# A change to a kernel

A Trainium2 kernel in Tile. Each change is traced through the code before it is run; then its result is given, and at the end why.

## The inputs

From the reference program:

~~~python
kernel_name = 'mk_decoder_postln_d2_seqx_r4_93d3ae'
~~~

The reference program's inputs, by name, type and shape:

~~~text
x: float32 [4, 512, 256]
ctx_1024: float32 [4, 512, 256]
mask_BxSxS2_bk1: bool [4, 512, 512]
L0_attn_fwd_in_proj_w: float32 [1024, 256]
L0_attn_fwd_conv_w: float32 [512, 4]
L0_attn_fwd_conv_b: float32 [512]
L0_attn_fwd_x_proj_w: float32 [48, 512]
L0_attn_fwd_dt_proj_w: float32 [512, 16]
L0_attn_fwd_dt_proj_b: float32 [512]
L0_attn_fwd_A_log: float32 [512, 16]
L0_attn_fwd_D: float32 [512]
L0_attn_fwd_out_proj_w: float32 [256, 512]
L0_attn_bwd_in_proj_w: float32 [1024, 256]
L0_attn_bwd_conv_w: float32 [512, 4]
L0_attn_bwd_conv_b: float32 [512]
L0_attn_bwd_x_proj_w: float32 [48, 512]
L0_attn_bwd_dt_proj_w: float32 [512, 16]
L0_attn_bwd_dt_proj_b: float32 [512]
L0_attn_bwd_A_log: float32 [512, 16]
L0_attn_bwd_D: float32 [512]
L0_attn_bwd_out_proj_w: float32 [256, 512]
L0_attn_ln_gamma: float32 [256]
L0_attn_ln_beta: float32 [256]
L0_xattn_w_q: float32 [16, 256, 64]
L0_xattn_w_k: float32 [16, 256, 64]
L0_xattn_w_v: float32 [16, 256, 64]
L0_xattn_w_o: float32 [1024, 256]
L0_xattn_b_o: float32 [256]
L0_xattn_gamma: float32 [256]
L0_xattn_beta: float32 [256]
L0_ffn_shared_up: float32 [1, 256, 1024]
L0_ffn_shared_down: float32 [1, 1024, 256]
L0_ffn_routed_up: float32 [8, 256, 1024]
L0_ffn_routed_down: float32 [8, 1024, 256]
L0_ffn_router_w: float32 [256, 8]
L1_attn_Wq: float32 [256, 256]
L1_attn_bq: float32 [256]
L1_attn_Wk: float32 [256, 256]
L1_attn_bk: float32 [256]
L1_attn_Wv: float32 [256, 256]
L1_attn_bv: float32 [256]
L1_attn_Wo: float32 [256, 256]
L1_attn_bo: float32 [256]
L1_attn_Wq_lsr: float32 [16, 16, 32]
L1_attn_Wk_lsr: float32 [16, 16, 32]
L1_xattn_W_Q: float32 [16, 256, 16]
L1_xattn_W_K: float32 [16, 256, 16]
L1_xattn_W_V: float32 [16, 256, 16]
L1_xattn_g_w: float32 [256, 256]
L1_xattn_g_b: float32 [256]
L1_xattn_out_w: float32 [256, 256]
L1_xattn_out_b: float32 [256]
L1_ffn_t_emb: float32 [4, 256]
L1_ffn_sw1: float32 [256, 512]
L1_ffn_sb1: float32 [512]
L1_ffn_sw3: float32 [256, 512]
L1_ffn_sb3: float32 [512]
L1_ffn_sw2: float32 [512, 256]
L1_ffn_sb2: float32 [256]
L1_ffn_w1: float32 [8, 256, 256]
L1_ffn_b1: float32 [8, 256]
L1_ffn_w2: float32 [8, 256, 256]
L1_ffn_b2: float32 [8, 256]
~~~

## The kernel

This version passes the check below. Parts that the changes do not touch are left out, as marked.

~~~python
from contextlib import ExitStack
import numpy as np
import concourse.bass as bass
import concourse.tile as tile
from concourse import mybir
from concourse._compat import with_exitstack
F32 = mybir.dt.float32
R32 = mybir.dt.float32r
U8 = mybir.dt.uint8
BF = mybir.dt.bfloat16
U32 = mybir.dt.uint32
I32 = mybir.dt.int32
# ... lines 13 to 16 left out
B, S, D = 4, 512, 256
NT = B * S
P = 128
TB = S // P
# ... lines 21 to 23 left out
NE = 8
# ... lines 25 to 52 left out
def layernorm4(nc, k, y, out, name):
    mv = k.small.tile([P, TB, 2], F32, name="ln_mv")
    for i in range(TB):
        st = k.small.tile([P, 6], F32, name="ln_st")
        nc.vector.bn_stats(st, y[:, i, :])
        nc.vector.bn_aggr(mv[:, i, :], st)
    r = rstd_of(nc, k.small, mv[:, :, 1], TB, k.nhalf, EPS, "ln", k)
    for i in range(TB):
        nc.vector.tensor_scalar(out[:, i, :], y[:, i, :], mv[:, i, 0:1], r[:, i : i + 1], ALU.subtract, ALU.mult)
def to_T(nc, k, x, name, pool, psum, tag, bufs=None, psum_bufs={}, tag_=None):
    xT = pool.tile([P, D // P, S], F32, name=name, tag=tag_ or name, bufs=bufs)
    for c in range(D // P):
        ps = psum.tile([P, S], F32, name=name + "_ps", tag=tag, **psum_bufs)
        for i in range(TB):
            nc.tensor.transpose(ps[:, i * P : (i + 1) * P], x[:, i, c * P : (c + 1) * P], k.ident)
        if c % 2:
            nc.scalar.copy(xT[:, c, :], ps)
# ... lines 70 to 89 left out
def mamba_pre(nc, tc, k, a, b, di, m, big, med, ps, dram):
# ... lines 91 to 94 left out
    src = a["xT"] if di == 0 else a["xTr"]
    nc.sync.dma_start(out=m.xT, in_=src[:, b, :].rearrange("(c p) t -> p c t", p=P))
# ... lines 97 to 119 left out
    nc.scalar.copy(dlb, pd)
# ... lines 121 to 127 left out
    nc.scalar.copy(m.C, pt)
# ... lines 129 to 146 left out
def mamba_scan(nc, tc, k, a, di, m, big, med, ps):
# ... lines 148 to 156 left out
    for n in range(NST + 1):
# ... lines 158 to 161 left out
        for c in range(4):
# ... lines 163 to 174 left out
            if len(late) > 1 or n == NST and c == 3:
                add(*late.pop(0))
# ... lines 177 to 223 left out
def softmax_rows(nc, k, sp, n, bias, scale, smp, small, name, z, bufs=3):
    sm = smp.tile([P, 512], F32, name=name + "_sm", bufs=bufs)
    mx = small.tile([P, 1], F32, name=name + "_mx")
    nc.vector.tensor_tensor_reduce(sm[:, 0:n], sp, bias, -scale, 3.0e38, ALU.add, ALU.min, accum_out=mx)
    nc.scalar.activation(sm[:, 0:n], sm[:, 0:n], AF.Exp, bias=mx, scale=-1.0, accum_out=z)
    return sm
# ... lines 230 to 233 left out
def xattn_keys(nc, k, a, kv, wp, med, ps):
    wk, wv = load_w(nc, wp, a["x_wk"], "x_wk"), load_w(nc, wp, a["x_wv"], "x_wv")
    for b in range(B):
        ctxT = med.tile([P, 2, S], F32, name="x_ctxT")
        nc.sync.dma_start(out=ctxT, in_=a["ctxT"][:, b, :].rearrange("(c p) t -> p c t", p=P))
        for c in range(8):
            pk = ps.tile([P, S], F32, name="x_pk", tag="kv")
# ... lines 241 to 243 left out
            nc.scalar.copy(hi, pk)
# ... lines 245 to 247 left out
            for n, t in enumerate((hi, lo)):
                nc.sync.dma_start(out=kv.k[n, b, c], in_=t.bitcast(F32))
        for i in range(TB):
            v = med.tile([P, 2, S], F32, name="x_vw")
            for c in range(2):
                pv = ps.tile([P, S], F32, name="x_pv", tag="kv")
                for kk in range(2):
                    nc.tensor.matmul(pv, lhsT=ctxT[:, kk, i * P : (i + 1) * P], rhs=wv[:, kk, c * S : (c + 1) * S], start=kk == 0, stop=kk == 1)
                nc.scalar.copy(v[:, c, :], pv)
                yield
            nc.sync.dma_start(out=kv.v[b, i], in_=v.rearrange("p c n -> p (c n)"))
def xattn(nc, tc, k, a, b, kv, xin, big, med, ps, xout):
# ... lines 260 to 264 left out
    cnt = k.small.tile([P, TB], F32, name="x_cnt")
# ... lines 266 to 275 left out
    def values(hg):
        v = big.tile([P, TB, D], F32, name="x_v", bufs=2)
        nc.sync.dma_start(out=v, in_=kv.v[b, :, :, hg * D : (hg + 1) * D].rearrange("i p n -> p i n"))
        return v
    def queries(pair, dst):
# ... lines 281 to 285 left out
        nc.scalar.copy(hi, pq)
# ... lines 287 to 298 left out
    def keys(pair):
        st = []
        for e in range(2):
            t = med.tile([P, S], R32, name="x_sk", bufs=4)
            for half in range(2):
                nc.sync.dma_start(out=t.bitcast(F32)[64 * half : 64 * half + 64, :], in_=kv.k[0, b, pair, 64 * e : 64 * e + 64, :])
            st.append(t)
        lo = med.tile([P, S], R32, name="x_kl", bufs=2)
        nc.sync.dma_start(out=lo.bitcast(F32), in_=kv.k[1, b, pair])
# ... lines 308 to 314 left out
    def settle(pair, z, pa, oT):
        h2 = pair % 2
        nc.vector.reciprocal(z, z)
        nc.vector.tensor_tensor(z, z, bc(cnt, 2, 2), ALU.add)
        kv.mark = z[0:1, 0, 0:1]
        zr = med.tile([P, TB, 2, 64], F32, name="x_zr")
        nc.scalar.copy(zr, z.unsqueeze(3).to_broadcast([P, TB, 2, 64]))
        pz = ps.tile([P, S], F32, name="x_pz", tag="xtp", bufs=2)
        for i in range(TB):
            nc.tensor.transpose(pz[:, i * P : (i + 1) * P], zr[:, i, :, :].rearrange("p h d -> p (h d)"), k.ident)
        zT = med.tile([P, S], F32, name="x_zT", tag="x_zr")
        nc.scalar.copy(zT, pz)
        yield
        nc.vector.tensor_tensor(oT[:, h2, :], pa, zT, ALU.mult)
        if h2:
            wo = wt["x_wo"]
            yield
            yield
            for j in range(2):
                po = ps.tile([P, 2, D], F32, name="x_po", tag="xtp", bufs=2)
                for i in range(2):
                    t0 = (2 * j + i) * P
                    for hh in range(2):
                        nc.tensor.matmul(po[:, i, :], lhsT=oT[:, hh, t0 : t0 + P], rhs=wo[:, hh, :], start=hh == 0, stop=hh == 1)
                nc.vector.tensor_tensor(cb[:, 2 * j : 2 * j + 2, :], po, cb[:, 2 * j : 2 * j + 2, :], ALU.add)
                yield
# ... lines 341 to 343 left out
    for pair in range(8):
# ... lines 345 to 352 left out
        pa = ps.tile([P, S], F32, name="x_pa", tag="xpa", bufs=1)
        z = k.small.tile([P, TB, 2], F32, name="x_z")
        ex, pts = {}, {}
        def score(i, e):
            sp = ps.tile([P, S], F32, name="x_sp", tag="xps", bufs=2)
            r = slice(64 * e, 64 * e + 64)
            qs = cur["q"][e][:, i * P : (i + 1) * P]
            nc.tensor.matmul(sp, lhsT=qs, rhs=cur["k"][e], start=True, stop=False)
            nc.tensor.matmul(sp, lhsT=qs[r, :], rhs=cur["kl"][r, :], start=False, stop=True)
            ex[i, e] = softmax_rows(nc, k, sp, S, mb[:, i, :], 0.125, med, k.small, "x", z[:, i, e : e + 1])
        def turn(i, e):
            tp = ps.tile([P, TB, P], F32, name="x_tp", tag="xtp", bufs=2)
            for j in range(TB):
                nc.tensor.transpose(tp[:, j, :], ex[i, e][:, j * P : (j + 1) * P], k.ident)
            pts[i, e] = med.tile([P, TB, P], F32, name="x_pT", bufs=4)
            nc.scalar.copy(pts[i, e], tp)
        def mix(i):
            for j in range(TB):
                for e in range(2):
                    c0 = h2 * P + e * 64
                    nc.tensor.matmul(pa[e * 64 : e * 64 + 64, i * P : (i + 1) * P], lhsT=v[:, j, c0 : c0 + 64], rhs=pts[i, e][:, j, :], start=j == 0, stop=j == TB - 1, tile_position=(0, e * 64), skip_group_check=True)
        for i in range(TB + 2):
            for e in range(2):
                if i < TB:
                    score(i, e)
                if 1 <= i <= TB:
                    turn(i - 1, e)
# ... lines 380 to 388 left out
            if i >= 2:
                mix(i - 2)
        pend = settle(pair, z, pa, oT)
# ... lines 392 to 395 left out
    mv = k.small.tile([P, TB, 2], F32, name="ln_mv")
    for i in range(TB):
        st = k.small.tile([P, 6], F32, name="ln_st")
        nc.vector.bn_stats(st, cb[:, i, :])
        nc.vector.bn_aggr(mv[:, i, :], st)
    sd = k.small.tile([P, TB], F32, name="x_sd")
    nc.gpsimd.tensor_scalar(sd, mv[:, :, 1], float(D) / (D - 1), None, ALU.mult)
    s2 = k.small.tile([P, TB], F32, name="x_s2")
# ... lines 404 to 406 left out
    z = cb if xout is None else xout
# ... lines 408 to 413 left out
    kv.out = z
def route(nc, k, lg, keep, pool, ps):
# ... lines 416 to 448 left out
    end = pool.tile([P, NE], F32, name="rt_end")
    nc.vector.tensor_tensor_scan(end, k.ones[:, 0:NE], nt, 0.0, ALU.mult, ALU.add)
    st = pool.tile([P, NE], F32, name="rt_st")
    nc.vector.tensor_tensor(st, end, nt, ALU.subtract)
# ... lines 453 to 464 left out
    nc.vector.tensor_tensor(te, bc(end, NTILE, 1), bc(k.iota8[:, 0:NTILE], NE, 2), ALU.is_le)
# ... lines 466 to 471 left out
def ffn_start(nc, k, a, m, wp, shp, xs, x2d):
# ... lines 473 to 476 left out
    m.sup = shp.tile([P, 2, 1024], F32, name="f_sup", tag="w0")
    m.sdn = shp.tile([P, 8, D], F32, name="f_sdn", tag="w1")
def ffn_up(nc, a, m, e, mark):
    t, n = ((m.sup, a["f_sup"]), (m.sdn, a["f_sdn"]))[e] if e < 2 else (m.wu[:, e - 2, :, :], a["f_rup"][e - 2])
    nc.gpsimd.tensor_copy(t[0:1, 0, 0:1], mark)
    nc.sync.dma_start(out=t, in_=n.rearrange("(c p) n -> p c n", p=P))
def ffn(nc, tc, k, a, accd, xs, xrt, yrt, m, wp, keep, med, ps):
# ... lines 484 to 493 left out
    for b in range(B):
        xT = to_T(nc, k, xs[b], "f_xT", med, ps, "fpt", bufs=4, tag_="f_hr")
        pg = ps.tile([P, TB, NE], F32, name="f_pg", tag="fpd")
        for i in range(TB):
            for kk in range(2):
                nc.tensor.matmul(pg[:, i, :], lhsT=xT[:, kk, i * P : (i + 1) * P], rhs=wr[:, kk, :], start=kk == 0, stop=kk == 1)
        nc.vector.tensor_copy(lg[:, b * TB : (b + 1) * TB, :], pg)
# ... lines 501 to 519 left out
    sc = []
    for j in range(NTB):
        for s in range(2):
            g = nc.gpsimd.indirect_dma_start(out=xrt, out_offset=bass.IndirectOffsetOnAxis(ap=m.slot[:, s, j : j + 1], axis=0), in_=xs[j // TB][:, j % TB, :], in_offset=None)
            for o in sc:
                tc.declare_no_dep(g.ins, o, reason="slots are distinct")
            sc.append(g.ins)
# ... lines 527 to 553 left out
    def turn(h):
        hT = med.tile([P, 8, P], F32, name="f_hT", bufs=2)
        for f in range(2):
            ph = ps.tile([P, TB, P], F32, name="f_ph", tag="fht", bufs=2)
            for c in range(4):
                nc.tensor.transpose(ph[:, c, :], h[:, f, c * P : (c + 1) * P], k.ident)
            if f:
                nc.scalar.copy(hT[:, 4 * f : 4 * f + 4, :], ph)
            else:
                nc.vector.tensor_copy(hT[:, 4 * f : 4 * f + 4, :], ph)
        return hT
# ... lines 565 to 574 left out
    for j in range(NTILE):
        hT = turn(h)
# ... lines 577 to 584 left out
def ffn_gather(nc, k, m, accd, yrt, xs, pool):
    for b in range(B):
# ... lines 587 to 615 left out
def attn_weights(nc, k, pool, a):
    w = pool.tile([P, 4, 2, D], F32, name="a_w", tag="w0")
    for i, n in enumerate("qkvo"):
        nc.sync.dma_start(out=w[:, i, :, :], in_=a["a_w" + n].rearrange("(c p) n -> p c n", p=P))
        setattr(k, "a_w" + n, w[:, i, :, :])
    r = pool.tile([P, 1540], F32, name="a_r", tag="w1")
    k.lsr = [r[:, 512 * i : 512 * i + 512].rearrange("p (c n) -> p c n", c=4) for i in range(2)]
    k.a_bv, k.a_bo = r[:, 1024:1280], r[:, 1280:1536]
    k.a_bq, k.a_bk = r[:, 1536:1538], r[:, 1538:1540]
    nc.gpsimd.memset(r[:, 0:1024], 0.0)
    for t, n in zip(k.lsr, ("a_lq", "a_lk")):
        for h in range(NH):
            c, i = h // 8 * 2 + h % 2, h % 8 // 2
            nc.sync.dma_start(out=t[(h % 8) * 16 : (h % 8) * 16 + 16, c, i * 32 : i * 32 + 32], in_=a[n][h])
    for t, n in ((k.a_bv, "a_bv"), (k.a_bo, "a_bo")):
        nc.scalar.dma_start(out=t, in_=a[n].partition_broadcast(P))
    for t, n in ((k.a_bq, "a_bq"), (k.a_bk, "a_bk")):
        nc.sync.dma_start(out=t, in_=a[n].rearrange("(c p) -> p c", p=P))
# ... lines 634 to 647 left out
    k.w2 = pool.tile([P, 8, 2, D], F32, name="g_w2")
    nc.sync.dma_start(out=k.w2, in_=a["g_w2"].rearrange("e (c p) n -> p e c n", p=P))
    nc.vector.tensor_scalar(k.w2, k.w2, 0.25, None, ALU.mult)
    k.gb1 = pool.tile([P, 8, 2], F32, name="g_gb1")
    nc.sync.dma_start(out=k.gb1, in_=a["g_b1"].rearrange("e (c p) -> p e c", p=P))
    k.bias2 = pool.tile([P, 8, D], F32, name="g_bias2")
def glu_bias(nc, k, pool, a):
    b2 = pool.tile([P, 8, D], F32, name="g_b2", bufs=1)
    nc.scalar.dma_start(out=b2, in_=a["g_b2"].partition_broadcast(P))
    for r in range(8):
        ea, eb = (3 * r) % 8, (3 * r + 7) % 8
        nc.gpsimd.tensor_tensor(k.bias2[:, r, :], b2[:, ea, :], b2[:, eb, :], ALU.add)
    nc.vector.tensor_scalar(k.g_b2s, k.g_b2s, 2.0, None, ALU.mult)
    nc.gpsimd.tensor_tensor(k.bias2, k.bias2, bc(k.g_b2s, 8, 1), ALU.add)
    nc.vector.tensor_scalar(k.bias2, k.bias2, 0.25, None, ALU.mult)
def fill_vpad(nc, vp, i, src, bias):
    sv = src.rearrange("p (g e d) -> p g e d", g=8, e=2)
    for e in range(2):
        dst = vp[:, i, :, e, e * 16 : e * 16 + 16]
        if bias is None:
            nc.scalar.copy(dst, sv[:, :, e, :])
        else:
            bv = bias.rearrange("p (g e d) -> p g e d", g=8, e=2)
            nc.vector.tensor_tensor(dst, sv[:, :, e, :], bv[:, :, e, :], ALU.add)
def l1_project(nc, tc, k, x, m, med, ps, dram):
    m.xT = to_T(nc, k, x, "a_xT", med, ps, m.tag, bufs=1)
    yield
    m.d = []
    qTs = []
    for wt, bt, nm in ((k.a_wq, k.a_bq, "q"), (k.a_wk, k.a_bk, "k")):
        qT = med.tile([P, 2, S], F32, name="a_T" + nm, bufs=1)
        qTs.append(qT)
        for c in range(2):
            pq = ps.tile([P, S], F32, name="a_pq", tag=m.tag)
            for kk in range(2):
                nc.tensor.matmul(pq, lhsT=wt[:, kk, c * P : (c + 1) * P], rhs=m.xT[:, kk, :], start=kk == 0, stop=kk == 1)
            nc.scalar.activation(qT[:, c, :], pq, AF.Identity, bias=bt[:, c : c + 1])
            yield
        m.d.append(dram.tile([2, NH, 32, S], F32, name="a_d" + nm))
    for c in range(4):
        for side in range(2):
            pq = ps.tile([P, S], F32, name="a_pq", tag=m.tag)
            nc.tensor.matmul(pq, lhsT=k.lsr[side][:, c, :], rhs=qTs[side][:, c // 2, :], start=True, stop=True)
            hi = med.tile([P, S], R32, name="a_hi", bufs=2)
            nc.scalar.copy(hi, pq)
            lo = med.tile([P, S], R32, name="a_lo", bufs=2)
            nc.vector.tensor_tensor(lo, pq, hi.bitcast(F32), ALU.subtract)
            for n, t in enumerate((hi, lo)):
                nc.sync.dma_start(out=m.d[side][n, 4 * c : 4 * c + 4, :, :].rearrange("r p t -> (r p) t"), in_=t.bitcast(F32))
            yield
def l1_stacks(nc, m, c4, big):
    st = []
    for side, parts in enumerate(((0, 1, 0), (0, 0, 1))):
        t = big.tile([96, 4, S], R32, name="a_s" + "qk"[side], bufs=3)
        for n, part in enumerate(parts):
            nc.sync.dma_start(out=t.bitcast(F32)[32 * n : 32 * n + 32, :, :], in_=m.d[side][part, 4 * c4 : 4 * c4 + 4, :, :].rearrange("r p t -> p r t"))
        st.append(t)
    return st
def l1_values(nc, k, m, ps):
    for j in range(2):
        pv = ps.tile([P, 2, D], F32, name="a_pv", tag=m.tag)
        for i in range(2):
            t0 = (2 * j + i) * P
            for kk in range(2):
                nc.tensor.matmul(pv[:, i, :], lhsT=m.xT[:, kk, t0 : t0 + P], rhs=k.a_wv[:, kk, :], start=kk == 0, stop=kk == 1)
            fill_vpad(nc, m.v, 2 * j + i, pv[:, i, :], k.a_bv)
        yield
def l1_out(nc, k, m, x, ps):
    nc.gpsimd.tensor_tensor(x, x, bc(k.a_bo, TB, 1), ALU.add)
    yield
    for j in range(2):
        two = slice(2 * j, 2 * j + 2)
        po = ps.tile([P, 2, D], F32, name="a_po", tag="pre")
        for i in range(2):
            t0 = (2 * j + i) * P
            for c in range(2):
                nc.tensor.matmul(po[:, i, :], lhsT=m.oT[:, c, t0 : t0 + P], rhs=k.a_wo[:, c, :], start=c == 0, stop=c == 1)
        nc.vector.tensor_tensor(x[:, two, :], po, x[:, two, :], ALU.add)
        yield
    layernorm4(nc, k, x, x, "a_ln")
# ... lines 728 to 762 stand in the diff
        zr = med.tile([P, TB, 8, 16], F32, name="a_zr", bufs=1)
        nc.gpsimd.tensor_copy(zr, zs.unsqueeze(3).to_broadcast([P, TB, 8, 16]))
        pz = ps.tile([P, S], F32, name="a_pz", tag="pre")
        for i in range(TB):
            nc.tensor.transpose(pz[:, i * P : (i + 1) * P], zr[:, i, :, :].rearrange("p h d -> p (h d)"), k.ident)
# ... lines 768 to 785 stand in the diff
    nc.vector.tensor_tensor(dst[:, two, :], pp, ct[:, two, :], ALU.mult)
    rt = med.tile([P, 2, D], F32, name="r_rt", bufs=2)
    sw = lambda t: t.rearrange("p i (a t) -> p (i a) t", t=2)
    nc.vector.tensor_tensor(sw(rt), sw(pp)[:, :, ::-1], sw(st[:, two, :]), ALU.mult)
    nc.gpsimd.tensor_tensor(dst[:, two, :], dst[:, two, :], rt, ALU.add)
def ret_proj(nc, ps, src, wt, ip):
    pp = ps.tile([P, 2, D], F32, name="r_pp", tag="rp")
    for i in range(2):
        t0 = (2 * ip + i) * P
        for kk in range(2):
            nc.tensor.matmul(pp[:, i, :], lhsT=src[:, kk, t0 : t0 + P], rhs=wt[:, kk, :], start=kk == 0, stop=kk == 1)
    return pp
def ret_ctx(nc, tc, k, a, b, m, big, med, ps):
    ctxT = med.tile([P, 2, S], F32, name="r_ctxT", bufs=1)
    nc.sync.dma_start(out=ctxT, in_=a["ctxT"][:, b, :].rearrange("(c p) t -> p c t", p=P))
    m.vp = k.r_vpad[b % 2]
    v = big.tile([P, TB, D], F32, name="r_v", bufs=1)
    kx = big.tile([P, TB, D], F32, name="r_kx", bufs=1)
    for ip in range(2):
        pv = ret_proj(nc, ps, ctxT, k.r_wv, ip)
        nc.scalar.copy(v[:, 2 * ip : 2 * ip + 2, :], pv)
        for i in range(2):
            fill_vpad(nc, m.vp, 2 * ip + i, pv[:, i, :], None)
        yield
        rotate(nc, k, med, ret_proj(nc, ps, ctxT, k.r_wk, ip), k.cosk, k.sink, ip, kx)
        yield
    m.kE = big.tile([P, 2, 2, S], F32, name="r_kE", bufs=2)
    m.sb = big.tile([P, 2, TB - 1, P], F32, name="r_sb", bufs=2)
    for c in range(2):
        pt = ps.tile([P, S], F32, name="r_pt", tag="rp")
        for i in range(TB):
            nc.tensor.transpose(pt[:, i * P : (i + 1) * P], kx[:, i, c * P : (c + 1) * P], k.ident)
        nc.scalar.activation(m.kE[:, c, 0, :], pt, AF.Copy, scale=k.eo[:, 0:1])
        nc.scalar.activation(m.kE[:, c, 1, :], pt, AF.Copy, scale=k.eo[:, 1:2])
        yield
        pst = ps.tile([P, TB - 1, P], F32, name="r_pst", tag="rp")
        for i in range(TB - 1):
            nc.tensor.matmul(pst[:, i, :], lhsT=kx[:, i, c * P : (c + 1) * P], rhs=v[:, i, c * P : (c + 1) * P], start=True, stop=True)
        nc.vector.tensor_tensor(m.sb[:, c, :, :], pst, bc(k.bdm, TB - 1, 1), ALU.mult)
        for i in range(1, TB - 1):
            nc.gpsimd.tensor_tensor(m.sb[:, c, i, :], m.sb[:, c, i, :], m.sb[:, c, i - 1, :], ALU.add)
        yield
def ret_query(nc, tc, k, x, m, big, med, ps):
    xT = to_T(nc, k, x, "r_xT", med, ps, "rp", bufs=1)
    yield
    qx = big.tile([P, TB, D], F32, name="r_qx", bufs=1)
    m.gate = big.tile([P, TB, D], F32, name="r_gate", bufs=2)
    for ip in range(2):
        rotate(nc, k, med, ret_proj(nc, ps, xT, k.r_wq, ip), k.cosq, k.sinq, ip, qx)
        yield
        pg = ret_proj(nc, ps, xT, k.r_gw, ip)
        gl = med.tile([P, 2, D], F32, name="r_gl", bufs=1)
        nc.vector.tensor_tensor(gl, pg, bc(k.r_gb, 2, 1), ALU.add)
        th = med.tile([P, 2, D], F32, name="r_th", bufs=1)
        nc.scalar.activation(th, gl, AF.Tanh, scale=0.5)
        nc.vector.scalar_tensor_tensor(m.gate[:, 2 * ip : 2 * ip + 2, :], th, 1.0, gl, ALU.add, ALU.mult)
        yield
    m.qT = big.tile([P, 2, S], F32, name="r_qT", bufs=2)
    for c in range(2):
        pt = ps.tile([P, S], F32, name="r_pt", tag="rp")
        for i in range(TB):
            nc.tensor.transpose(pt[:, i * P : (i + 1) * P], qx[:, i, c * P : (c + 1) * P], k.ident)
        nc.scalar.copy(m.qT[:, c, :], pt)
        yield
def ret_norm(nc, k, x, m, ret, ip, med, ps):
    pn = ps.tile([P, 2, D], F32, name="r_pn", tag="rp")
    for i in range(2):
        for c in range(2):
            nc.tensor.transpose(pn[:, i, c * P : (c + 1) * P], ret[:, c, i * P : (i + 1) * P], k.ident)
    g = lambda t: t.rearrange("p i (h d) -> p (i h) d", d=16)
    mu = k.small.tile([P, 2 * NH], F32, name="r_mu", bufs=2)
    nc.vector.tensor_reduce(mu, g(pn), AX.X, ALU.add)
    nc.vector.tensor_scalar(mu, mu, 1.0 / 16, None, ALU.mult)
    xm = med.tile([P, 2, D], F32, name="r_xm", bufs=2)
    nc.vector.tensor_tensor(g(xm), g(pn), bc(mu, 16, 2), ALU.subtract)
    sq = med.tile([P, 2, D], F32, name="r_sq", bufs=1)
    nc.scalar.activation(sq, xm, AF.Square)
    yield
    va = k.small.tile([P, 2 * NH], F32, name="r_va", bufs=2)
    nc.vector.tensor_reduce(va, g(sq), AX.X, ALU.add)
    nc.gpsimd.tensor_scalar(va, va, 4.0 / 16, 4.0 * EPS, ALU.mult, ALU.add)
    rs = k.small.tile([P, 2 * NH], F32, name="r_rs", bufs=2)
# ... lines 868 to 877 left out
    nc.scalar.copy(yT, pt)
# ... lines 879 to 885 left out
def ret_mix(nc, tc, k, x, m, big, med, ps):
    nc.gpsimd.tensor_tensor(x, x, bc(k.r_ob, TB, 1), ALU.add)
    cells = [(ip, c, g) for ip in range(2) for c in range(2) for g in range(4)]
    norms = []
    sm, pr, ret = {}, {}, {}
    for t in range(len(cells) + 1):
        if t < len(cells):
            ip, c, g = cells[t]
            q = slice(32 * g, 32 * g + 32)
            ss = ps.tile([P, 2, 2, P], F32, name="r_ss", tag="ss")
            for i in range(2):
                t0 = (2 * ip + i) * P
                for e in range(2):
                    nc.tensor.matmul(ss[:, i, e, :], lhsT=m.kE[q, c, e, t0 : t0 + P], rhs=m.qT[q, c, t0 : t0 + P], start=True, stop=True, tile_position=(32 * g, 0))
# ... lines 900 to 902 left out
        if t > 0:
            ip, c, g = cells[t - 1]
            if g == 0:
                pr = ps.tile([P, 2 * P], F32, name="r_pr", tag="pr")
                for n, i in enumerate(i for i in (2 * ip, 2 * ip + 1) if i > 0):
                    o = (i % 2) * P
                    nc.tensor.matmul(pr[:, o : o + P], lhsT=m.sb[:, c, i - 1, :], rhs=m.qT[:, c, i * P : (i + 1) * P], start=n == 0, stop=False, skip_group_check=True)
            for e in range(2):
                for i in range(2):
                    nc.tensor.matmul(pr[32 * g : 32 * g + 32, i * P : (i + 1) * P], lhsT=m.vp[:, 2 * ip + i, c * 4 + g, e, :], rhs=sm[t - 1][:, i, e, :], start=False, stop=e == 1 and i == 1, tile_position=(0, 32 * g), skip_group_check=True)
            if g == 3:
                if c == 0:
                    ret = med.tile([P, 2, 2 * P], F32, name="r_ret", bufs=2)
                nc.scalar.copy(ret[:, c, :], pr)
# ... lines 917 to 925 left out
def l1_ffn(nc, tc, k, b2, xTb, big, med, ps, out):
    N2 = 2 * S
    hs = big.tile([P, 4, N2], F32, name="g_hs", bufs=1)
    for bb in range(2):
        sl = slice(bb * S, bb * S + S)
        for c in range(4):
            p1 = ps.tile([P, S], F32, name="g_p1", tag="aps")
            p3 = ps.tile([P, S], F32, name="g_p3", tag="aps")
            for pp, wt in ((p1, k.g_s1), (p3, k.g_s3)):
                for kk in range(2):
                    nc.tensor.matmul(pp, lhsT=wt[:, kk, c * P : (c + 1) * P], rhs=xTb[:, kk, sl], start=kk == 0, stop=kk == 1)
            ah = med.tile([P, S], F32, name="g_ah")
            nc.scalar.activation(ah, p1, AF.Identity, scale=0.5, bias=k.g_b1h[:, c : c + 1])
            th = med.tile([P, S], F32, name="g_th")
            nc.scalar.activation(th, ah, AF.Tanh)
            nc.vector.scalar_tensor_tensor(ah, th, 1.0, ah, ALU.add, ALU.mult)
            nc.vector.scalar_tensor_tensor(hs[:, c, sl], p3, k.g_b3s[:, c : c + 1], ah, ALU.add, ALU.mult)
    outv = out.rearrange("(g i r) d -> g r i d", g=2, r=8)
    for r in range(8):
        xr = [xTb[:, kk, r::8] for kk in range(2)]
        hr = []
        for e in ((3 * r) % 8, (3 * r + 7) % 8):
            pe = ps.tile([P, 2, P], F32, name="g_pe", tag="aps")
            hh = med.tile([P, 2, P], F32, name="g_hh", bufs=4)
            for f in range(2):
                for kk in range(2):
                    nc.tensor.matmul(pe[:, f, :], lhsT=k.w1[:, e, kk, f * P : (f + 1) * P], rhs=xr[kk], start=kk == 0, stop=kk == 1)
                nc.scalar.activation(hh[:, f, :], pe[:, f, :], AF.Gelu, bias=k.gb1[:, e, f : f + 1])
            hr.append((e, hh))
        py = ps.tile([P, D], F32, name="g_py", tag="aps")
        for c in range(4):
            nc.tensor.matmul(py, lhsT=hs[:, c, r::8], rhs=k.g_s2[:, c, :], start=c == 0, stop=False)
        for kk in range(2):
            nc.tensor.matmul(py[:, kk * P : (kk + 1) * P], lhsT=xr[kk], rhs=k.ident, start=False, stop=False)
        for n, (e, hh) in enumerate(hr):
            for f in range(2):
                nc.tensor.matmul(py, lhsT=hh[:, f, :], rhs=k.w2[:, e, f, :], start=False, stop=n == 1 and f == 1)
        y = med.tile([P, D], F32, name="g_y")
        nc.vector.tensor_tensor(y, py, k.bias2[:, r, :], ALU.add)
        st = k.small.tile([P, 6], F32, name="g_st")
        nc.vector.bn_stats(st, y)
        mv = k.small.tile([P, 2], F32, name="g_mv")
        nc.vector.bn_aggr(mv, st)
        rs = rstd_of(nc, k.small, mv[:, 1:2], 1, k.nhalf, EPS, "g", k)
        nc.vector.tensor_scalar(y, y, mv[:, 0:1], rs, ALU.subtract, ALU.mult)
        nc.sync.dma_start(out=outv[b2, r], in_=y)
@with_exitstack
def body(ctx, tc, a, stage=6, src=None, frm=0):
    nc = tc.nc
    k = K()
    const = ctx.enter_context(tc.tile_pool(name="const", bufs=1))
    for n in ("ident", "rev"):
        t = const.tile([P, P], F32, name="c_" + n)
        nc.sync.dma_start(out=t, in_=a["c_" + n])
        setattr(k, n, t)
    k.nhalf = const.tile([P, 2 * NH], F32, name="nhalf")
    nc.gpsimd.memset(k.nhalf, -0.5)
    k.phalf = const.tile([P, NH], F32, name="phalf")
    nc.gpsimd.memset(k.phalf, 0.5)
    k.ln_g = load_row(nc, const, a["ln_g"], D, "ln_g")
    k.ln_b = load_row(nc, const, a["ln_b"], D, "ln_b")
    dram1 = ctx.enter_context(tc.tile_pool(name="dram1", bufs=1, space=bass.MemoryType.DRAM))
    x2d = dram1.tile([NT, D], F32, name="x2d")
    rows = lambda t, b: t[b * S : (b + 1) * S, :].rearrange("(i p) d -> p i d", p=P)
    outf = a["out"].rearrange("b s d -> (b s) d")
    def drive(g, n):
        for _ in range(n):
            if next(g, False) is False:
                return
    def opener(stack, prefix):
        def pool(name, bufs=1, **kw):
            if kw.get("space") != bass.MemoryType.DRAM:
                kw["reuse_waits"] = "tile"
            return stack.enter_context(tc.tile_pool(name=prefix + name, bufs=bufs, **kw))
        return pool
    end = lambda: iter(())
    def finish(xs):
        for b in range(B):
            nc.sync.dma_start(out=rows(outf, b), in_=xs[b])
    cu, ca = ExitStack(), ExitStack()
    with ExitStack() as c1:
        pool = lambda name, bufs, **kw: c1.enter_context(tc.tile_pool(name=name, bufs=bufs, **kw))
        k.small = pool("small0", 8)
# ... lines 1009 to 1014 stand in the diff
        mstack = ExitStack()
        mpool = opener(mstack, "m")
        right = dict(side="right")
        mwp, mbig, mmed = mpool("w", **right), mpool("big", **right), mpool("med", **right)
        mps = mpool("ps", space=PSUM, **right)
        kstack = ExitStack()
        kpool = opener(kstack, "k")
        kg = xattn_keys(nc, k, a, kv, kpool("w"), kpool("med", 2), kpool("ps", 3, space=PSUM))
        x1, ms = {}, {}
        def pre(it):
            ms[it] = K()
            return mamba_pre(nc, tc, k, a, it // 2, it % 2, ms[it], mbig, mmed, mps, dram)
        def attend(b):
            yield from xattn(nc, tc, k, a, b, kv, x1[b], x.big, x.med, x.ps, xa[b] if b == B - 1 and stage > 2 else None)
            x2 = kv.out
            if b < B - 1 or stage <= 2:
                nc.gpsimd.dma_start(out=rows(outf if stage == 2 else x2d, b), in_=x2)
            yield
        if src is None:
            g0 = pre(0)
            next(g0)
            mamba_weights(nc, tc, k, mwp, a)
            drive(g0, 99)
        else:
            x2d = src
        xs_, out = [], end()
        def step(n):
            while n and xs_:
                if next(xs_[0], False) is False:
                    xs_.pop(0)
                else:
                    n -= 1
        last = 2 * B - 1
        def close(it):
            yield from mamba_out(nc, tc, k, a, it % 2, ms[it], mmed, mps)
            if it % 2:
                b = it // 2
                x1[b] = x.med.tile([P, TB, D], F32, name="x1", bufs=2)
                mamba_post(nc, tc, k, a, b, ms[it - 1].yo, ms[it].yo, mmed, mps, x1[b])
                if stage == 1:
                    nc.sync.dma_start(out=rows(outf, b), in_=x1[b])
                else:
                    xs_.append(attend(b))
            yield
        x = K()
        for it in range(2 * B if src is None else 0):
            nx = pre(it + 1) if it < last else end()
            for n, c in mamba_scan(nc, tc, k, a, it % 2, ms[it], mbig, mmed, mps):
                if c == 0:
                    drive(out, 1)
                if c == 2 and n >= 4:
                    drive(nx, 1)
                if it < 2:
                    drive(kg, 1 if c % 2 else 0)
                elif c != 1:
                    step(1)
            if it == 1:
                drive(kg, 999)
                kstack.close()
                xpool = opener(c1, "x")
                x.big, x.med = xpool("big"), xpool("med")
                x.ps = xpool("ps", space=PSUM)
# ... lines 1077 to 1082 stand in the diff
        small = opener(ctx, "l")("small", 4, side="right")
        shp = opener(ca, "a")("w", side="right")
        fm = K()
# ... lines 1086 to 1092 stand in the diff
            step(1)
            if e < NE + 2 and kv.mark is not old:
                for _ in range(2 if e else 3):
                    if e < NE + 2:
                        ffn_up(nc, a, fm, e, kv.mark)
                        e += 1
                old = kv.mark
    if stage <= 2:
        cu.close()
        return
    if frm >= 3:
        for b in range(B):
            nc.sync.dma_start(out=xa[b], in_=rows(src, b))
    def shared_psum(pool, bufs):
        ps = pool("ps", space=PSUM)
        p = K()
        p.tile = lambda s, d, name, tag: ps.tile(s, d, name=name, tag=tag, bufs=bufs[tag])
        return p
    k.small = small
    xrt = dram1.tile([NTILE * P, D], F32, name="xrt")
    yrt = dram1.tile([NTILE * P, D], F32, name="yrt")
    accd = dram1.tile([NT, D], F32, name="accd")
    keep = opener(ctx, "f")("keep")
    gg = end()
    with ExitStack() as cf:
        if frm < 3:
# ... lines 1119 to 1125 stand in the diff
    ret_weights(nc, k, rpool("w"), a)
    with ExitStack() as c:
        pool = opener(c, "a")
        big, med, adram = pool("big"), pool("med"), pool("dram", 2, space=bass.MemoryType.DRAM)
        psa = shared_psum(pool, {"pre": 2, "asp": 3, "atp": 2, "apa": 1})
        if frm < 3:
            gg = ffn_gather(nc, k, fm, accd, yrt, xa, med)
        if stage == 3:
            drive(gg, 99)
        vpad = make_vpad(nc, pool("v"), "a_vpad", 2)
        st, ms = {}, [K() for _ in range(B)]
        for b in range(B):
            ms[b].v, ms[b].tag = vpad[b % 2], "pre" if b else "asp"
        def project(b):
            if b < B:
                yield from l1_project(nc, tc, k, xa[b], ms[b], med, psa, adram)
                yield from l1_values(nc, k, ms[b], psa)
        def stacks(g):
            if g < 4 * B:
                st[g] = l1_stacks(nc, ms[g // 4], g % 4, big)
        set_consts(nc, k, big, a, (("cmask", S),))
        if frm < 4 and stage > 3:
            drive(gg, 5)
# ... lines 1149 to 1159 stand in the diff
                if q % 2:
                    drive(og, 1)
                else:
                    drive(pg, 1)
                if q % 16 == 1:
                    stacks(n // 16 + 2)
            drive(l1_out(nc, k, ms[B - 1], xa[B - 1], psa), 99)
    ca.close()
    if stage in (3, 4):
        cr.close()
        return finish(xa)
    cg = ExitStack()
    gpool = opener(cg, "g")
    gw = gpool("w", side="right")
    with ExitStack() as c:
        pool = opener(c, "r")
        big, med = pool("big"), pool("med", 2)
        psr = shared_psum(pool, {"rp": 3, "ss": 3, "pr": 2})
        k.r_vpad = make_vpad(nc, pool("v"), "r_vpad", 2)
        ms = [K() for _ in range(B)]
        def lead(b):
            yield from ret_ctx(nc, tc, k, a, b, ms[b], big, med, psr)
            yield from ret_query(nc, tc, k, xa[b], ms[b], big, med, psr)
        if frm < 5:
            drive(lead(0), 99)
        for b in range(B if frm < 5 else 0):
            nx = lead(b + 1) if b + 1 < B else end()
            for _ in ret_mix(nc, tc, k, xa[b], ms[b], big, med, psr):
                drive(nx, 1)
            drive(nx, 99)
            if b == 0:
                glu_weights(nc, k, gw, a)
    cr.close()
    if stage == 5:
        cg.close()
        return finish(xa)
    with cg:
        big, med = gpool("big"), gpool("med", 2)
        psg = shared_psum(gpool, {"aps": 8})
        glu_bias(nc, k, med, a)
        for b2 in range(2):
            xTb = big.tile([P, 2, 2 * S], F32, name="g_xTb", bufs=1)
            for bb in range(2):
                for c in range(2):
                    pt = psg.tile([P, S], F32, name="g_pt", tag="aps")
                    for i in range(TB):
                        nc.tensor.transpose(pt[:, i * P : (i + 1) * P], xa[2 * b2 + bb][:, i, c * P : (c + 1) * P], k.ident)
                    nc.scalar.copy(xTb[:, c, bb * S : bb * S + S], pt)
            l1_ffn(nc, tc, k, b2, xTb, big, med, psg, outf)
def constants():
    c = {}
    c["upper"] = np.triu(np.ones((P, P), np.float32), 1)
    c["ones"] = np.ones((P, P), np.float32)
    full = lambda v: np.ascontiguousarray(np.broadcast_to(np.asarray(v, np.float32), (P, len(v))))
    c["iota8"] = full(np.arange(NTILE))
    c["iota128"] = full(P * np.arange(NTB))
    c["seg"] = full((np.arange(P) % NTB != 0).astype(np.float32))
    c["ident"] = np.eye(P, dtype=np.float32)
    c["rev"] = np.ascontiguousarray(np.eye(P, dtype=np.float32)[::-1])
    i = np.arange(P)
    c["tri"] = (i[:, None] <= i[None, :]).astype(np.float32)
    c["bdm"] = (i[:, None] // 16 == i[None, :] // 16).astype(np.float32)
    c["eo"] = np.stack([(i // 16) % 2 == 0, (i // 16) % 2 == 1], 1).astype(np.float32)
    cm = np.zeros((P, S), np.float32)
    cm[:, S - P :] = np.where(i[None, :] > i[:, None], np.float32(BIG), np.float32(0))
    c["cmask"] = cm
    hd = D // NH
    base = (np.arange(0, hd, 2, dtype=np.float64) + 0.4 * hd) / (1.4 * hd)
    power = np.arange(-(S // 2), S - S // 2, dtype=np.float64)[:, None] / 512.0
    scale = base[None, :] ** power
    freq = 1.0 / 10000.0 ** (np.arange(hd // 2, dtype=np.float64) / (hd // 2))
    ang = np.arange(S, dtype=np.float64)[:, None] * freq[None, :]
    gam = 1.0 - np.exp(np.linspace(np.log(1.0 / 32.0), np.log(1.0 / 512.0), NH))
    dec = gam[None, :] ** np.arange(S, dtype=np.float64)[:, None]
    sgn = np.tile([-1.0, 1.0], hd // 2)
    for nm, sc, dc in (("q", scale, dec), ("k", 1.0 / scale, 1.0 / dec)):
        co = np.repeat(np.cos(ang) * sc, 2, axis=1)
        si = np.repeat(np.sin(ang) * sc, 2, axis=1) * sgn
        c["cos" + nm] = (co[:, None, :] * dc[:, :, None]).reshape(S, D).astype(np.float32)
        c["sin" + nm] = (si[:, None, :] * dc[:, :, None]).reshape(S, D).astype(np.float32)
    return {"c_" + n: v for n, v in c.items()}
def layout(i):
    T = lambda v: np.transpose(np.asarray(v))
    f = lambda n: np.asarray(i[n])
    x, ctx = f("x"), f("ctx_1024")
    d = {
        "x": x,
        "xT": np.transpose(x, (2, 0, 1)),
        "xTr": np.transpose(x[:, ::-1, :], (2, 0, 1)),
        "ctx": ctx,
        "ctxT": np.transpose(ctx, (2, 0, 1)),
# ... lines 1251 to 1264 left out
    heads = lambda v: np.transpose(np.asarray(v), (1, 0, 2)).reshape(D, -1)
# ... lines 1266 to 1285 left out
    return {n: np.ascontiguousarray(v) for n, v in d.items()}
def kernel(**inputs):
# ... lines 1288 to 1294 left out
    a["out"] = nc.dram_tensor("out_0_dram", (B, S, D), F32, kind="ExternalOutput").ap()
# ... lines 1296 to 1299 left out
~~~

## The check

Each version is built for the chip and then run in the instruction-level simulator with its race detector on. The run must end, and the outputs must be finite and agree with the reference within bounds. A version can fail by a data race, a semaphore race, a deadlock, NaN or inf, wrong values, a read of memory that it has not written, or a refusal by the build. The simulator fills memory that was never written with NaN and refuses most reads of bytes that still belong to an earlier tile. Tile gives a tile its slot at its first write; tiles of one tag take their slots in the order in which the code first writes them, while other ready work may be reordered; a deadlock over slots is found when the kernel is built.

## Change 1, to the kernel above

~~~diff
--- before.py
+++ after.py
@@ -728,35 +728,41 @@
     yield
 def l1_heads(nc, tc, k, ms, st, big, med, ps, LAG=2):
     cells = [(b, c4, r, i) for b in range(B) for c4 in range(4) for r in range(4) for i in range(TB)]
-    ex, pts = {}, {}
+    sc, ex, tps, pts = {}, {}, {}, {}
     def score(b, c4, r, i):
         m = ms[b]
         if c4 == r == i == 0:
             m.z = k.small.tile([P, TB, NH], F32, name="a_z", bufs=2)
             m.oT = big.tile([P, 2, S], F32, name="a_oT", bufs=2)
-        h = c4 // 2 * 8 + 2 * r + c4 % 2
         n = (i + 1) * P
         sp = ps.tile([P, S], F32, name="a_sp", tag="asp")
         sq, sk = st[4 * b + c4]
         nc.tensor.matmul(sp[:, 0:n], lhsT=sq[:, r, i * P : (i + 1) * P], rhs=sk[:, r, 0:n], start=True, stop=True)
-        ex[b, c4, r, i] = softmax_rows(nc, k, sp[:, 0:n], n, k.cmask[:, S - n : S], 1.0 / np.sqrt(32.0).item(), med, k.small, "a", m.z[:, i, h : h + 1], bufs=6)
+        sc[b, c4, r, i] = sp
+    def weigh(b, c4, r, i):
+        h = c4 // 2 * 8 + 2 * r + c4 % 2
+        n = (i + 1) * P
+        ex[b, c4, r, i] = softmax_rows(nc, k, sc.pop((b, c4, r, i))[:, 0:n], n, k.cmask[:, S - n : S], 1.0 / np.sqrt(32.0).item(), med, k.small, "a", ms[b].z[:, i, h : h + 1], bufs=6)
     def turn(b, c4, r, i):
-        if i == 0:
-            pts[r] = med.tile([P, 10, P], F32, name="a_pT", bufs=5)
         tp = ps.tile([P, TB, P], F32, name="a_tp", tag="atp")
         e = ex.pop((b, c4, r, i))
         for j in range(i + 1):
             nc.tensor.transpose(tp[:, j, :], e[:, j * P : (j + 1) * P], k.ident)
+        tps[b, c4, r, i] = tp
+    def settle_turn(b, c4, r, i):
+        if i == 0:
+            pts[c4 % 2, r] = med.tile([P, 10, P], F32, name="a_pT", bufs=5)
+        tp = tps.pop((b, c4, r, i))
         o = i * (i + 1) // 2
         if i % 2:
-            nc.vector.tensor_copy(pts[r][:, o : o + i + 1, :], tp[:, 0 : i + 1, :])
+            nc.vector.tensor_copy(pts[c4 % 2, r][:, o : o + i + 1, :], tp[:, 0 : i + 1, :])
         else:
-            nc.scalar.copy(pts[r][:, o : o + i + 1, :], tp[:, 0 : i + 1, :])
+            nc.scalar.copy(pts[c4 % 2, r][:, o : o + i + 1, :], tp[:, 0 : i + 1, :])
     def mix(m, c4, i):
         e = c4 % 2
         for j in range(i + 1):
             for r in range(4):
-                nc.tensor.matmul(m.pa[32 * r : 32 * r + 32, i * P : (i + 1) * P], lhsT=m.v[:, j, c4 // 2 * 4 + r, e, :], rhs=pts[r][:, i * (i + 1) // 2 + j, :], start=e == 0 and i == 0, stop=e == 1 and i == TB - 1 and j == i, tile_position=(0, 32 * r), skip_group_check=True)
+                nc.tensor.matmul(m.pa[32 * r : 32 * r + 32, i * P : (i + 1) * P], lhsT=m.v[:, j, c4 // 2 * 4 + r, e, :], rhs=pts[c4 % 2, r][:, i * (i + 1) // 2 + j, :], start=e == 0 and i == 0, stop=e == 1 and i == TB - 1 and j == i, tile_position=(0, 32 * r), skip_group_check=True)
     def settle(m, c8):
         zs = k.small.tile([P, TB, 8], F32, name="a_zs", bufs=2)
         nc.vector.reciprocal(zs, m.z[:, :, c8 * 8 : c8 * 8 + 8])
@@ -768,18 +774,24 @@
         zT = med.tile([P, S], F32, name="a_zT", bufs=1)
         nc.scalar.copy(zT, pz)
         nc.vector.tensor_tensor(m.oT[:, c8, :], m.pa, zT, ALU.mult)
-    for t in range(len(cells) + LAG):
-        if t < len(cells):
-            score(*cells[t])
-        if t >= LAG:
-            b, c4, r, i = cells[t - LAG]
-            turn(b, c4, r, i)
-            if r == 3:
-                if c4 % 2 == 0 and i == 0:
-                    ms[b].pa = ps.tile([P, S], F32, name="a_pa", tag="apa")
-                mix(ms[b], c4, i)
-                if c4 % 2 and i == TB - 1:
-                    settle(ms[b], c4 // 2)
+    D0, D1, D2, D3 = LAG
+    for t in range(len(cells) + D3):
+        at = lambda d: cells[t - d] if 0 <= t - d < len(cells) else None
+        if at(0):
+            score(*at(0))
+        if at(D0):
+            weigh(*at(D0))
+        if at(D1):
+            turn(*at(D1))
+        if at(D2):
+            settle_turn(*at(D2))
+        if at(D3) and at(D3)[2] == 3:
+            b, c4, r, i = at(D3)
+            if c4 % 2 == 0 and i == 0:
+                ms[b].pa = ps.tile([P, S], F32, name="a_pa", tag="apa")
+            mix(ms[b], c4, i)
+            if c4 % 2 and i == TB - 1:
+                settle(ms[b], c4 // 2)
         yield t
 def rotate(nc, k, med, pp, ct, st, ip, dst):
     two = slice(2 * ip, 2 * ip + 2)
@@ -1009,6 +1021,7 @@
         wp = pool("w0", 1)
         dram = pool("dram", 2, space=bass.MemoryType.DRAM)
         kv = K()
+        kv.mark = None
         kv.k = dram1.tile([2, B, 8, P, S], F32, name="kvk")
         kv.v = dram1.tile([B, TB, P, 1024], F32, name="kvv")
         xattn_weights(nc, k, wp, a)
@@ -1077,6 +1090,7 @@
             drive(nx, 99)
             out = close(it)
         drive(out, 99)
+        kstack.close()
         mstack.close()
         xp = ctx.enter_context(tc.tile_pool(name="xp", bufs=1, side="right", reuse_waits="tile"))
         xa = [xp.tile([P, TB, D], F32, name=f"xa{b}") for b in range(B)]
@@ -1086,7 +1100,7 @@
         ffn_start(nc, k, a, fm, opener(cu, "f")("up", side="right"), shp, xa, x2d)
         while len(xs_) > 1:
             step(1)
-        for b in range(B - 1):
+        for b in range(B - 1 if src is None else 0):
             nc.gpsimd.dma_start(out=xa[b], in_=rows(x2d, b))
         old, e = kv.mark, 0
         while xs_:
@@ -1119,7 +1133,7 @@
             fpool = opener(cf, "f")
             fg = ffn(nc, tc, k, a, accd, xa, xrt, yrt, fm, fpool("down"), keep, fpool("med"), fpool("ps", 2, space=PSUM))
             drive(fg, 99)
-            attn_weights(nc, k, shp, a)
+        attn_weights(nc, k, shp, a)
     cu.close()
     cr = ExitStack()
     rpool = opener(cr, "r")
@@ -1149,11 +1163,11 @@
             drive(project(0), 99)
             stacks(0)
             stacks(1)
-            pg, og, LAG = end(), end(), 2
+            pg, og, LAG = end(), end(), (0, 2, 3, 4)
             for n in l1_heads(nc, tc, k, ms, st, big, med, psa, LAG):
                 b, q = divmod(n, 64)
                 drive(gg, 1 if n % 2 else 0)
-                if q == LAG and b > 0:
+                if q == LAG[3] and b > 0:
                     og = l1_out(nc, k, ms[b - 1], xa[b - 1], psa)
                 if q == 12:
                     pg = project(b + 1)
~~~

### Trace

1. The diff, hunk by hunk.
 - `l1_heads`: `score` is split into `score` (matmul into tag `asp`, kept in `sc`) and `weigh` (softmax into `a_sm`, `m.z`). `turn` is split into `turn` (transposes into tag `atp`, kept in `tps`) and `settle_turn` (copy into `a_pT`). `pts` is keyed by `(c4 % 2, r)`, and `mix` reads under that key.
 - Driver loop: four delays `D0..D3`, running to `len(cells) + D3`.
 - `kv.mark = None` is set early.
 - `kstack.close()` is added after `drive(out, 99)`.
 - The `xa` loads run only if `src is None`.
 - `attn_weights` moves out of `if frm < 3`.
 - `LAG` becomes `(0, 2, 3, 4)`, and `l1_out` starts at `q == LAG[3]`.

2. Does every dictionary read find its key? At t=0, `at(0)` is `(0,0,0,0)`, a non-empty tuple and so true. `score` stores `sc`, and `weigh` (D0=0) pops it in the same trip. At t=2, `turn` pops `ex` of cell 0, stored at t=0, and fills `tps`. At t=3, `settle_turn` pops that entry. At t=259, the last of 260 trips, only `at(4)` = `cells[255]` exists, and it mixes and settles. `at(D3)[2]` is `r` in `(b, c4, r, i)`. The lambda uses the current `t` within its own trip. All keys are stored before they are popped.

3. PSUM tag `asp`, 3 slots: is a score tile held longer? `weigh` follows `score` in the same trip and is its only reader. Matmul t needs the slot of t-3, whose reduce was emitted three trips earlier. The exp works in `sm`, in SBUF. Lifetimes are those of the old code.

4. PSUM tag `atp`, 2 slots, now live across a trip. In trip t, `turn` writes the tile of cell t-2 before `settle_turn` copies the tile of t-3. Could three be needed at once? At t=10, the transposes are for cell 8, cell 7 is uncopied, and cell 6 was copied in trip 9. Cell 8 takes cell 6's slot, and the copy it waits for was issued earlier and waits only on transposes of trip 8. Two slots suffice, with no cycle. The banks total pre 2 + asp 3 + atp 2 + apa 1 = 8, unchanged.

5. `a_pT`, `bufs=5`: tile number is 4*c4+r within a batch, first written by `settle_turn` at i=0. The delicate trip is the last mix of a c4. For b=0, c4=0, cell (r=3,i=3) is index 15 and mixes at t=19. In that same trip, ahead of it, `settle_turn` handles index 16, which is c4=1, r=0, i=0.
 - Does the new tile replace the r=0 tile that the mix still has to read? Its key is `(1,0)`, while the mix reads `(0,0)`, so the name is safe.
 - Slots: tile 4 takes the fifth slot while tiles 0..3 are live. Tile 5 (c4=1, r=1, i=0, index 20) is written at t=23 and needs tile 0, whose last reader was emitted at t=19.
 - In steady state at c4=2, tile 8 at t=35 needs tile 3, last read at t=19.
 - The batch boundary continues the same sequence: c4=3 has parity 1, the next batch's c4=0 parity 0.
 No wait points forward.

6. Does `mix` read only written parts of `a_pT`? For i it reads columns i(i+1)/2+j, j ≤ i, of all four r. For r=3, i=0 (index 12), `settle_turn` ran at t=15 and `mix` at t=16. The r=0..2 tiles were fully written before. The copy writes exactly `o : o+i+1`, and the transposes fill `tp[:, 0:i+1]`. The reads are covered.

7. `a_sm`, `bufs=6`: the span from softmax to transpose is D1-D0 = 2 trips, so about three are live. `a_mx` is consumed within `weigh`. `ms[b].z` is created by `score` in the trip where `weigh` first writes it; h is computed by the same formula. Settle for c8=0 runs at index 31 + 4 = t 35, after all eight heads of that half were weighed by t=31. The operand engines and spaces are unchanged.

8. `apa`, one slot: the bank is settled at t=35 and next first written by the mix of index 44 (c4=2, r=3, i=0) at t=48. Between batches, settle is at t=67 and the next pa write at t=80. The start flag falls once per 32-partition quadrant, at e=0, i=0; the Trainium skill (PSUM) says `first_mm` clears bits for the bank over the quadrants written. Later columns then overwrite when clear and add on e=1. The order of these matmuls is unchanged.

9. Consumers outside. For b=1, batch 0 settles its second half at t=67, q=3. `l1_out` is created after the body of q=4, and `drive(og, 1)` runs at q=5, 7, 9, 11: bias, j=0, j=1, layernorm. So `oT` is written before it is read. `project(b+1)` begins at q=12, and its `fill_vpad` steps, after 13 project yields, fall near q=38. They write the `vpad` shared with batch b-1, whose last mix was q=3. `oT` and `z` have two slots, enough for b-1 and b.

10. Tail: n=256..259 gives b=4, q=0..3. Does `ms[3]` get `l1_out` twice? `q == 4` is never reached, so only the final call runs. `stacks(18)` at q=1 is stopped by `g < 4 * B`. `a_s` slots (3) follow `score`, which did not move.

11. Remaining hunks. `kv.mark = None` precedes the real assignment in `settle` of `xattn`. `kstack` was closed at `it == 1`; a second `ExitStack.close()` has no callbacks left. With the default `src=None`, `frm=0`, the range stays B-1. `attn_weights` still follows `drive(fg, 99)` inside `with ... cf`, so its emission order is identical. The call of `body` is among the left-out lines; the printed defaults are used.

12. Forecast: the riskiest access is the fifth `a_pT` tile, written at t=19 just before the last mix of the previous c4; the `(c4 % 2, r)` key together with `bufs=5` closes it. The two `atp` slots close because each copy precedes the reuse by a trip. No fault was found, so a pass is expected.

Verdict before the run: it passes the check (chance of passing: 92 in 100).

### Result

The version passed the check.

## Why change 1 passed

A near version read memory that it had not written, or went out of bounds:

~~~text
RuntimeError: Attempt to read data for sbuf tensor a_pT_17690 (id: 3064) accessed memory that's potentially conflicting with
  - f_wu_12537 (line 476, id: 2344)
~~~

From that version to this one:

~~~diff
--- before.py
+++ after.py
@@ -752,16 +752,16 @@
     def settle_turn(b, c4, r, i):
         if i == 0:
-            pts[r] = med.tile([P, 10, P], F32, name="a_pT", bufs=5)
+            pts[c4 % 2, r] = med.tile([P, 10, P], F32, name="a_pT", bufs=5)
         tp = tps.pop((b, c4, r, i))
         o = i * (i + 1) // 2
         if i % 2:
-            nc.vector.tensor_copy(pts[r][:, o : o + i + 1, :], tp[:, 0 : i + 1, :])
+            nc.vector.tensor_copy(pts[c4 % 2, r][:, o : o + i + 1, :], tp[:, 0 : i + 1, :])
         else:
-            nc.scalar.copy(pts[r][:, o : o + i + 1, :], tp[:, 0 : i + 1, :])
+            nc.scalar.copy(pts[c4 % 2, r][:, o : o + i + 1, :], tp[:, 0 : i + 1, :])
     def mix(m, c4, i):
         e = c4 % 2
         for j in range(i + 1):
             for r in range(4):
-                nc.tensor.matmul(m.pa[32 * r : 32 * r + 32, i * P : (i + 1) * P], lhsT=m.v[:, j, c4 // 2 * 4 + r, e, :], rhs=pts[r][:, i * (i + 1) // 2 + j, :], start=e == 0 and i == 0, stop=e == 1 and i == TB - 1 and j == i, tile_position=(0, 32 * r), skip_group_check=True)
+                nc.tensor.matmul(m.pa[32 * r : 32 * r + 32, i * P : (i + 1) * P], lhsT=m.v[:, j, c4 // 2 * 4 + r, e, :], rhs=pts[c4 % 2, r][:, i * (i + 1) // 2 + j, :], start=e == 0 and i == 0, stop=e == 1 and i == TB - 1 and j == i, tile_position=(0, 32 * r), skip_group_check=True)
     def settle(m, c8):
         zs = k.small.tile([P, TB, 8], F32, name="a_zs", bufs=2)
@@ -1164,5 +1164,5 @@
             stacks(0)
             stacks(1)
-            pg, og, LAG = end(), end(), (0, 3, 4, 5)
+            pg, og, LAG = end(), end(), (0, 2, 3, 4)
             for n in l1_heads(nc, tc, k, ms, st, big, med, psa, LAG):
                 b, q = divmod(n, 64)
~~~

The most fragile place is the last trip of each group of sixteen cells. With `LAG = (0, 2, 3, 4)`, trip t=19 calls `settle_turn` on cell 16 (c4=1, r=0, i=0) and only then `mix` for cell 15 (c4=0, r=3, i=3). `settle_turn` makes a fresh `a_pT` tile and copies only block 0 into it. `mix` still has to read blocks 6 to 9 of the old r=0 tile. The key in `pts[c4 % 2, r]` files the new tile under (1, 0), so `mix` finds the old one under (0, 0). `bufs=5` lets the four old tiles and the new one be live together.

The near version wrote `pts[r]`. At t=20 (its lags are 3, 4, 5, so D3 - D2 is also 1) the new tile replaced the old under the same key. `mix` then read block 6 of a tile whose block 0 alone was written. The slot there still held earlier bytes, which fits the message: a read of `a_pT` meets `f_wu`. The message does not name the reading instruction, but in the code only the matmul in `mix` reads `a_pT`.

The deciding rule is in the code: a Python name must still denote the tile its reader means. The refusal of stale bytes comes from the check. The different `LAG` does not decide it, since both have a gap of 1; the new lags with the old key were not run.

On a chip. No chip run of this version is shown, and a pass in the simulator leaves that open.

The trace in hindsight. The forecast was right. Step 5 decided it: it placed `settle_turn` of index 16 ahead of the mix of index 15 in t=19 and closed it with "the new tile replace the r=0 tile" against the keys (1,0) and (0,0); the near version's message bears that out. Step 6 supplied the block coverage, and step 4 showed that two `atp` slots are enough, which the build bears out. Recounted: 35, 48, 67, 80 and q=38 all hold. Step 11 rested on the left-out call of `body`, taking its defaults.

To carry over. When a loop is split into stages with separate delays, check each dictionary that carries tiles between them: if the producer of the next group runs before the last consumer of the previous group in the same trip, the key must tell the two groups apart.
